# Reworked schedule of second-half K and V ring loads around the boundary between the two attention passes, on the SP and Pool queues

A Trainium2 kernel in raw Bass for eight cores, reviewed for correctness before it was run.

## The reference

~~~python
import numpy as np
import jax
import jax.numpy as jnp
def _softmax(x, axis=-1):
    return jax.nn.softmax(x, axis=axis)
def _gelu(x):
    return jax.nn.gelu(x, approximate=True)
def _silu(x):
    return jax.nn.silu(x)
def _sigmoid(x):
    return jax.nn.sigmoid(x)
def _layernorm(x, axis=-1, eps=1e-5):
    m = jnp.mean(x, axis=axis, keepdims=True)
    v = jnp.var(x, axis=axis, keepdims=True)
    return (x - m) / jnp.sqrt(v + eps)
def _scatter_add(tgt, idx, src, axis=0):
    return tgt.at[idx].add(src)
def _segment_sum(src, seg, n):
    return jax.ops.segment_sum(src, seg, n)
kernel_name = 'mk_macaron_d1_jaxref_2048_02b817'
def setup_inputs(seed: int = 0):
    np.random.seed(seed)
    _w = jnp.asarray
    def _L0_attn_setup():
        import jax, jax.numpy as jnp
        import numpy as np
        HIDDEN = 2048
        NUM_HEADS = 16
        HEAD_DIM = 128
        WINDOW = 1024
        ROPE_THETA = 10000.0
        B, L = (1, 4096)
        def _apply_rotary(x, cos, sin):
            d2 = x.shape[-1] // 2
            x1, x2 = (x[..., :d2], x[..., d2:])
            return jnp.concatenate([x1 * cos - x2 * sin, x2 * cos + x1 * sin], axis=-1)
        key = jax.random.key(seed)
        k0, k1, k2, k3, k4 = jax.random.split(key, 5)
        s = 1.0 / np.sqrt(HIDDEN)
        return {'hidden_states': jax.random.normal(k0, (B, L, HIDDEN), dtype=jnp.float32), 'wq': jax.random.normal(k1, (HIDDEN, NUM_HEADS * HEAD_DIM), dtype=jnp.float32) * s, 'wk': jax.random.normal(k2, (HIDDEN, NUM_HEADS * HEAD_DIM), dtype=jnp.float32) * s, 'wv': jax.random.normal(k3, (HIDDEN, NUM_HEADS * HEAD_DIM), dtype=jnp.float32) * s, 'wo': jax.random.normal(k4, (NUM_HEADS * HEAD_DIM, HIDDEN), dtype=jnp.float32) * s}
    _L0_attn_in = _L0_attn_setup()
    def _L0_ffn_setup():
        import jax, jax.numpy as jnp
        import numpy as np
        TOP_K = 2
        SCALING = 32.0 / 16.0
        key = jax.random.key(seed)
        k1, k2, k3, k4 = jax.random.split(key, 4)
        B, S, D = (4, 2048, 2048)
        E, R = (8, 16)
        x = jax.random.normal(k1, (B, S, D), dtype=jnp.float32)
        gate_w = jax.random.normal(k2, (E, D), dtype=jnp.float32) * 0.02
        lora_A = jax.random.normal(k3, (E, R, D), dtype=jnp.float32) * 0.02
        lora_B = jax.random.normal(k4, (E, D, R), dtype=jnp.float32) * 0.02
        return {'x': x, 'gate_w': gate_w, 'lora_A': lora_A, 'lora_B': lora_B}
    _L0_ffn_in = _L0_ffn_setup()
    _d = {
        "L0_attn_hidden_states": _L0_attn_in["hidden_states"],
        "L0_attn_wq": _L0_attn_in["wq"],
        "L0_attn_wk": _L0_attn_in["wk"],
        "L0_attn_wv": _L0_attn_in["wv"],
        "L0_attn_wo": _L0_attn_in["wo"],
        "L0_ffn_gate_w": _L0_ffn_in["gate_w"],
        "L0_ffn_lora_A": _L0_ffn_in["lora_A"],
        "L0_ffn_lora_B": _L0_ffn_in["lora_B"],
    }
    _x0 = _d["L0_attn_hidden_states"]
    _d["L0_attn_hidden_states"] = jax.random.normal(jax.random.fold_in(jax.random.key(seed), 1), (4, 4096, 2048), dtype=_x0.dtype)
    del _x0
    return _d
def reference(L0_attn_hidden_states, L0_attn_wq, L0_attn_wk, L0_attn_wv, L0_attn_wo, L0_ffn_gate_w, L0_ffn_lora_A, L0_ffn_lora_B):
    def _L0_attn_ref(hidden_states, wq, wk, wv, wo):
        import jax, jax.numpy as jnp
        import numpy as np
        HIDDEN = 2048
        NUM_HEADS = 16
        HEAD_DIM = 128
        WINDOW = 1024
        ROPE_THETA = 10000.0
        B, L = (1, 4096)
        def _apply_rotary(x, cos, sin):
            d2 = x.shape[-1] // 2
            x1, x2 = (x[..., :d2], x[..., d2:])
            return jnp.concatenate([x1 * cos - x2 * sin, x2 * cos + x1 * sin], axis=-1)
        Bsz, Ln, _ = hidden_states.shape
        dtype = hidden_states.dtype
        scale = HEAD_DIM ** (-0.5)
        def split_heads(x):
            return x.reshape(Bsz, Ln, NUM_HEADS, HEAD_DIM).transpose(0, 2, 1, 3)
        q = split_heads(hidden_states @ wq)
        k = split_heads(hidden_states @ wk)
        v = split_heads(hidden_states @ wv)
        inv_freq = 1.0 / ROPE_THETA ** (jnp.arange(0, HEAD_DIM, 2, dtype=jnp.float32) / HEAD_DIM)
        pos = jnp.arange(Ln, dtype=jnp.float32)
        freqs = pos[:, None] * inv_freq[None, :]
        cos = jnp.cos(freqs).astype(dtype)
        sin = jnp.sin(freqs).astype(dtype)
        q = _apply_rotary(q, cos, sin)
        k = _apply_rotary(k, cos, sin)
        q_pos = jnp.arange(Ln)[:, None]
        k_pos = jnp.arange(Ln)[None, :]
        valid = (k_pos > q_pos - WINDOW) & (k_pos <= q_pos)
        neg = jnp.finfo(dtype).min
        attn = jnp.einsum('bhqd,bhkd->bhqk', q, k) * scale
        attn = jnp.where(valid, attn, neg)
        attn = jax.nn.softmax(attn, axis=-1)
        out = jnp.einsum('bhqk,bhkd->bhqd', attn, v)
        out = out.transpose(0, 2, 1, 3).reshape(Bsz, Ln, NUM_HEADS * HEAD_DIM)
        return out @ wo
    def _L0_ffn_ref(x, gate_w, lora_A, lora_B):
        import jax, jax.numpy as jnp
        import numpy as np
        TOP_K = 2
        SCALING = 32.0 / 16.0
        D = x.shape[-1]
        xf = x.reshape(-1, D)
        T = xf.shape[0]
        E = gate_w.shape[0]
        probs = jax.nn.softmax(xf @ gate_w.T, axis=-1)
        w, sel = jax.lax.top_k(probs, TOP_K)
        w = w / jnp.sum(w, axis=-1, keepdims=True)
        combine = jnp.zeros((T, E), dtype=xf.dtype).at[jnp.arange(T)[:, None], sel].add(w)
        h = jnp.einsum('td,erd->ter', xf, lora_A)
        out = jnp.einsum('ter,te,eor->to', h, combine, lora_B) * SCALING
        return out.reshape(x.shape[:-1] + (out.shape[-1],))
    x = L0_attn_hidden_states
    x = x + 0.5 * _L0_ffn_ref(_layernorm(x, axis=-1), L0_ffn_gate_w, L0_ffn_lora_A, L0_ffn_lora_B)
    x = x + _L0_attn_ref(_layernorm(x, axis=-1), L0_attn_wq, L0_attn_wk, L0_attn_wv, L0_attn_wo)
    x = x + 0.5 * _L0_ffn_ref(_layernorm(x, axis=-1), L0_ffn_gate_w, L0_ffn_lora_A, L0_ffn_lora_B)
    return x
~~~

## The kernel before

This version deadlocked:

~~~text
DeadlockException: Deadlock detected!
simulate(): machine quiescent with 5 timeline(s) still parked — deadlock:
  core 0 I-17535: parked on SemWait { wait: SyncWait { sync_type: semaphore, id: 170, ant_name: Some("t_p1"), wait_mode: sem_ge_imm, wait_value: Some(528), wait_reg: None }, receive_overhead_ns: 12 }
  core 0 I-27604: parked on SemWait { wait: SyncWait { sync_type: semaphore, id: 201, ant_name: Some("s_mm"), wait_mode: sem_ge_imm, wait_value: Some(103), wait_reg: None }, receive_overhead_ns: 11 }
  core 0 I-32733: parked on SemWait { wait: SyncWait { sync_type: semaphore, id: 170, ant_name: Some("t_p1"), wait_mode: sem_ge_imm, wait_value: Some(528), wait_reg: None }, receive_overhead_ns: 4 }
  core 0 I-35855: parked on SemWait { wait: SyncWait { sync_type: semaphore, id: 170, ant_name: Some("t_p1"), wait_mode: sem_ge_imm, wait_value: Some(528), wait_reg: None }, receive_overhead_ns: 8 }
  core 0 I-38868: parked on SemWait { wait: SyncWait { sync_type: semaphore, id: 201, ant_name: Some("s_mm"), wait_mode: sem_ge_imm, wait_value: Some(104), wait_reg: None }, receive_overhead_ns: 0 }
  Core 0: PE waits for SP, SP waits for PE.
  The program has branches, so an instruction said to be still to come may never run.
[cut]
~~~

Parts that the change does not touch are left out, as marked.

~~~python
import numpy as np
import ml_dtypes
import concourse.bass as bass
import concourse.mybir as mybir
from concourse.bass_utils import run_bass_kernel_spmd
from concourse.bass import AP
from collections import namedtuple
from contextlib import ExitStack
F32 = mybir.dt.float32
BF16 = mybir.dt.bfloat16
U8 = mybir.dt.uint8
U32 = mybir.dt.uint32
AX = mybir.AxisListType.X
ALU = mybir.AluOpType
AF = mybir.ActivationFunctionType
BSZ, SEQ, D = 4, 4096, 2048
NH, HD, WIN = 16, 128, 1024
NCH = 16
SCALE_Q = float(128.0 ** -0.5)
NEG = -1.0e30
ER = 128
GAW = 8 + ER
G = 5
RING = 16
PTB = 7
PTW = 1280
QORD = (2, 3, 0, 1)
MAXT, MAXQ = 22, 18
Role = namedtuple("Role", "NT OFF NQ")
ROLES = (Role(18, 0, 18), Role(22, 8, 14))
FIRST = (0, 18)
def own_rows(core):
    r = core % 2
    return core // 2, FIRST[r] * 128, ROLES[r].NQ * 128
def bf(x):
    return np.asarray(x, dtype=ml_dtypes.bfloat16)
def _rope_tables(positions):
    ntiles = len(positions) // 128
# ... lines 39 to 41 left out
    s = (-np.sin(fr)).reshape(ntiles, 128, 64).transpose(1, 0, 2).reshape(128, ntiles * 64)
    return np.ascontiguousarray(c, np.float32), np.ascontiguousarray(s, np.float32)
def _host_prepare(x, wq, wk, wv, wo, gate_w, lora_A, lora_B):
    r_, c_ = np.arange(128)[:, None], np.arange(128)[None, :]
# ... lines 46 to 59 left out
    for b in range(BSZ):
        for r in range(2):
            R = ROLES[r]
            t0 = FIRST[r] - R.OFF
            xe = np.zeros((MAXT, 128, D), np.float32)
            xe[0:R.NT] = x[b, t0 * 128:(t0 + R.NT) * 128].reshape(R.NT, 128, D)
            c2, s2 = _rope_tables(t0 * 128 + np.arange(MAXT * 128))
            in_maps.append(dict(shared, x_ext=xe, c2=c2, s2=s2,
                                role=np.array([[r]], np.uint32)))
    return in_maps
SEMS = (
    "ld_cst", "eps", "ld_tab", "ld_ga", "ld_bs", "ld_x0", "ld_x1",
# ... lines 72 to 86 left out
class Kern:
    def __init__(self, nc, ctx):
        self.nc = nc
        dt = lambda n, s, d, k: nc.dram_tensor(n, s, d, kind=k).ap()
# ... lines 91 to 114 left out
        sb = lambda n, s, d: ctx.enter_context(nc.sbuf_tensor(n, s, d))
# ... lines 116 to 167 left out
        self.ps = ctx.enter_context(nc.psum_tensor("ps_all", [128, 4096], F32))
        self.S = Sems(*[ctx.enter_context(nc.semaphore(n)) for n in SEMS])
        S = self.S
# ... lines 171 to 187 left out
    def bank(self, b, c0=0, c1=512):
        return self.ps[:, b * 512 + c0:b * 512 + c1]
    def ring_k(self, m, n, h):
        a = self.w2[:, (m % RING) * 1024 + h * 128:(m % RING) * 1024 + h * 128 + 128]
        return AP(a.tensor, a.offset, [list(a.ap[0]), [1024, n], [1, 128]])
    def ring_v(self, m, h):
        o = (RING + m % RING) * 1024 + h * 128
        return self.w2[:, o:o + 128]
    def w(self, t, qd, c):
        return t[:, qd * 8192 + c * 512:qd * 8192 + c * 512 + 512]
class Count:
    def __init__(self, sem):
# ... lines 200 to 205 left out
def k_unit(R, t, qd):
    if t < G:
        return qd * G + t
    if t < R.NT - 4:
        return 8 * t + qd
    return 8 * (R.NT - 4) + 4 * (t - (R.NT - 4)) + qd
def v_unit(R, t, qd):
    if t < G:
        return 4 * G + qd * G + t
    if t < R.NT - 4:
        return 8 * t + 4 + qd
    return 8 * (R.NT - 4) + 16 + 4 * (t - (R.NT - 4)) + qd
def kv_order(t, qd):
    return qd * G + t if t < G else 4 * t + qd
def ln1(f):
    return 2 * f if f else 1
def ln2(R, f):
    return 2 * f + 3 if f < R.NT - 1 else 2 * R.NT
def masked(R, a):
    b1 = max(0, min(a, R.NQ) - max(0, 8 - R.OFF))
    b2 = max(0, a - R.NQ - max(0, 8 - R.OFF))
    return 8 * (b1 + b2)
def tile_of(R, a):
    ph, i = divmod(a, R.NQ)
    e = i + R.OFF
    full = e >= 8
    kv = list(range(e - 7, e + 1)) if full else list(range(0, e + 1))
    return ph, e, kv, full
def last_use(R, m):
    ph, t = divmod(m, R.NT)
    return ph * R.NQ + min(t + 8, R.NT - 1) - R.OFF
def o_left(e, K, R, quad):
    if quad < 2 * R.NQ:
        e.wait_ge(K.o_st[quad % 3], 16 * (quad // 3 + 1))
    else:
        e.wait_ge(K.o_t[quad % 3], 16 * len(range(2 * R.NQ + (quad - 2 * R.NQ) % 3, quad + 1, 3)))
def pe_gate(e, K, F, bank, xnT):
    S = K.S
# ... lines 244 to 250 left out
def pe_gate_a(e, K, f):
    S = K.S
# ... lines 253 to 257 left out
def pe_y01_a(e, K, f):
    S = K.S
# ... lines 260 to 263 left out
def pe_y23_a(e, K, f):
    S = K.S
# ... lines 266 to 269 left out
def pe_unit(e, K, r, t, qd, w, ld):
    S = K.S
# ... lines 272 to 325 left out
def pe_q(e, K, i, k, c0, c1):
    S = K.S
# ... lines 328 to 338 left out
def pe_scores(e, K, R, a, h):
    S = K.S
    ph, et, kv, full = tile_of(R, a)
    n = 8 * a + h
    base = ph * R.NT
    if h == 0:
        for m in range(max(0, base + et - 3), base + et + 1):
            e.wait_ge(K.ld_k[m % 4], 16 * (m // 4 + 1))
        if ph == 0:
            e.wait_ge(S.t_q0, 16 * (a + 1))
        else:
            e.wait_ge(S.t_qs, 16 * (a - R.NQ + 1))
    if h == 4 and ph == 0:
        e.wait_ge(S.t_q1, 16 * (a + 1))
    if n >= 2:
        e.wait_ge(S.a_exp, n - 1)
    q = K.qT[a % 2][:, h * 128:(h + 1) * 128]
    reg = K.ps[:, (n % 2) * 1024:(n % 2) * 1024 + 1024]
    nplain = 8 if full else len(kv) - 1
    b = 0
    while b < nplain:
        m = base + kv[b]
        r = min(4 - b % 4, nplain - b, RING - m % RING)
        x = e.matmul(reg[:, b * 128:(b + r) * 128].rearrange("p (r k) -> p r k", k=128), q,
                     K.ring_k(m, r, h), start=True, stop=True)
        b += r
    if full:
        if n >= 1:
            e.wait_ge(S.a_max, n)
        x = e.matmul(K.bank(4, (n % 4) * 128, (n % 4) * 128 + 128), q,
                     K.ring_k(base + et - 8, 1, h)[:, 0, :], start=True, stop=True)
    else:
        reg = reg[:, b * 128:(b + 1) * 128]
        e.matmul(reg, K.id_sb[:], K.mc_sb[:], start=True, stop=False)
        x = e.matmul(reg, q, K.ring_k(base + et, 1, h)[:, 0, :], start=False, stop=True)
    x.then_inc(S.s_mm, 1)
def pe_av(e, K, R, a, pr):
    S = K.S
    ph, et, kv, full = tile_of(R, a)
    base = ph * R.NT
    if pr == 0:
        for m in range(max(0, base + et - 3), base + et + 1):
# ... lines 381 to 388 left out
    for h in (2 * pr, 2 * pr + 1):
# ... lines 390 to 395 left out
        for b in range(len(kv)):
            col = 9 if (full and b == 7) else b
            x = e.matmul(out, pT[:, col * 128:(col + 1) * 128], K.ring_v(base + kv[b], h),
                         start=(b == 0), stop=(not full and b == len(kv) - 1))
        if full:
            x = e.matmul(out, pT[:, 1024:1152], K.ring_v(base + et - 8, h),
                         start=False, stop=True)
    x.then_inc(S.av_mm, 1)
def pe_phase_b1(e, K, R):
    S = K.S
# ... lines 406 to 442 left out
def pe_o(e, K, R, i, qd, c0, c1):
    S = K.S
# ... lines 445 to 461 left out
def pe_phase_b2(e, K, R):
    S = K.S
    for i in range(R.NQ + 3):
# ... lines 465 to 467 left out
        F = R.NT + i - 3
# ... lines 469 to 529 left out
def dve_aggr(e, K, L):
    S = K.S
    e.wait_ge(S.ln_st, 4 * L + 4)
    e.bn_aggr(K.mv[L % 2][:], K.stat[L % 2][:]).then_inc(S.ln_var, 1)
def dve_ln(e, K, L, xu, out):
    S = K.S
# ... lines 536 to 541 left out
def dve_ln1(e, K, f):
    S = K.S
# ... lines 544 to 547 left out
def dve_ln2(e, K, R, f):
    S = K.S
# ... lines 550 to 553 left out
def dve_gates(e, K, own, F, lg, hh):
    S = K.S
# ... lines 556 to 584 left out
def dve_y(e, K, F, s, xu, bank):
    S = K.S
# ... lines 587 to 589 left out
def dve_rope(e, K, r, t, src):
    S = K.S
# ... lines 592 to 650 left out
def dve_rope_q(e, K, R, i, k):
    g = 4 * i + k
    e.wait_ge(K.S.q_ev, g + 1)
    dve_rope(e, K, 4 * R.NT + g, i + R.OFF, K.q_sb[QORD[k]])
def dve_max(e, K, R, a, h):
    S = K.S
    ph, et, kv, full = tile_of(R, a)
    n = 8 * a + h
    e.wait_ge(S.s_mm, n + 1)
# ... lines 660 to 667 left out
def dve_rcp(e, K, quad):
    S = K.S
# ... lines 670 to 693 left out
def dve_o(e, K, R, i, qd):
    S = K.S
# ... lines 696 to 703 left out
def dve_phase_b2(e, K, R, own):
    S = K.S
    for i in range(R.NQ + 3):
# ... lines 707 to 709 left out
        F = R.NT + i - 3
# ... lines 711 to 734 left out
        if o2:
            dve_o(e, K, R, i - 2, 3)
            L = 2 * R.NT + i - 2
# ... lines 738 to 754 left out
def act_rstd(e, K, L):
    S = K.S
# ... lines 757 to 762 left out
def act_ge(e, K, F):
    S = K.S
    e.wait_ge(S.g_dl, F + 1)
    e.activation(K.ge[:], K.gdl[:, 0:1], AF.Exp).then_inc(S.g_ge, 1)
def act_k(e, K, R, t, qd):
    S = K.S
# ... lines 769 to 773 left out
def act_v(e, K, R, t, qd):
    S = K.S
# ... lines 776 to 829 left out
def act_q(e, K, R, i, k):
    S = K.S
    g, qd = 4 * i + k, QORD[k]
    if i >= 1:
        e.wait_ge((S.t_q0, S.t_q1, S.st_q0, S.st_q1)[qd], 16 * i)
    else:
        e.wait_ge(K.st_k[qd], 16 * R.NT)
    e.wait_ge(S.q_mm, g + 1)
    e.activation(K.q_sb[qd], K.bank(5 + g % 2), AF.Copy, scale=SCALE_Q).then_inc(S.q_ev, 1)
def act_exp(e, K, R, a, h):
    S = K.S
    ph, et, kv, full = tile_of(R, a)
    n, w = 8 * a + h, 128 * len(kv)
    e.wait_ge(S.a_max, n + 1)
# ... lines 844 to 847 left out
                 accum_out=K.sums[:, n % 16:n % 16 + 1]).then_inc(S.a_exp, 1)
def act_av(e, K, R, quad):
    S = K.S
    e.wait_ge(S.av_mm, 2 * quad + 2)
    e.wait_ge(S.a_rcp, quad + 1)
    if quad >= 3:
        o_left(e, K, R, quad - 3)
    for j in range(4):
        c = 4 * (quad % 4) + j
        i = e.activation(K.o_sb[quad % 3][:, j * 128:(j + 1) * 128],
                         K.bank(7, j * 128, (j + 1) * 128), AF.Copy, scale=K.rcp[:, c:c + 1])
    i.then_inc(S.av_ev, 1)
def act_phase_b1(e, K, R):
    for d in range(4):
        e.wait_ge(K.st_v[d], 16 * R.NT)
    for i in range(2):
        for k in range(4):
            act_q(e, K, R, i, k)
    for a in range(R.NQ):
        q = a + 2 < R.NQ
        for h in range(8):
            act_exp(e, K, R, a, h)
            if h in (1, 3, 5, 7) and q:
                act_q(e, K, R, a + 2, h // 2)
            if h == 2 and a >= 1:
                act_av(e, K, R, 2 * a - 1)
            if h == 6:
                act_av(e, K, R, 2 * a)
def act_ln3(e, K, R, j):
    S = K.S
    L = 2 * R.NT + j
    act_rstd(e, K, L)
    e.wait_ge(S.ln_rstd, L + 1)
    e.activation(K.nmr[:], K.mv[L % 2][:, 0:1], AF.Copy,
                 scale=K.rstd[L % 2][:, 0:1]).then_inc(S.ln_nm, 1)
    e.wait_ge(S.ln_nm, j + 1)
    if j >= 1:
        e.wait_ge(S.t_x3, 16 * j)
    e.activation(K.x3, K.xu[j % 2][:], AF.Identity, bias=K.nmr[:, 0:1],
                 scale=K.rstd[L % 2][:, 0:1]).then_inc(S.x3_ap, 1)
def act_phase_b2(e, K, R):
    S = K.S
    for i in range(R.NQ + 3):
        a = R.NQ + i
        att = i < R.NQ
        o2 = 0 <= i - 2 < R.NQ
        ffn = 0 <= i - 3 < R.NQ
        if att:
            act_exp(e, K, R, a, 0)
        if ffn:
            act_ge(e, K, R.NT + i - 3)
        if att:
            act_exp(e, K, R, a, 1)
            act_exp(e, K, R, a, 2)
        if i <= R.NQ:
            act_av(e, K, R, 2 * a - 1)
        if att:
            act_exp(e, K, R, a, 3)
        if o2:
            act_ln3(e, K, R, i - 2)
        if att:
            act_exp(e, K, R, a, 4)
            act_exp(e, K, R, a, 5)
            act_exp(e, K, R, a, 6)
            act_av(e, K, R, 2 * a)
            act_exp(e, K, R, a, 7)
        if o2:
            e.wait_ge(S.g_mm, R.NT + i - 1)
            if ffn:
                e.wait_ge(S.g_ch, R.NT + i - 2)
            e.activation(K.g_sb[:], K.bank(7, 0, GAW), AF.Copy).then_inc(S.g_cp, 1)
def load_quarter(e, wd, dst, qd, sem):
    e.dma_start(out=dst[:, qd * 8192:(qd + 1) * 8192].rearrange("p (c w) -> p c w", c=NCH),
                in_=wd[:, qd * 512:(qd + 1) * 512].rearrange("(c p) w -> p c w", p=128)
                ).then_inc(sem, 16)
def cast_piece(e, K, j):
    wd, wb, sem = (K.wqd, K.wqb, K.S.cast_q) if j < 16 else (K.wod, K.wob, K.S.cast_o)
    qd, g = divmod(j % 16, 4)
    e.dma_start(out=wb[qd][:, g * 4:(g + 1) * 4, :],
                in_=wd[g * 512:(g + 1) * 512, qd * 512:(qd + 1) * 512].rearrange(
                    "(c p) w -> p c w", p=128)).then_inc(sem, 16)
def load_cast(e, wb, dst, qd, sem):
    e.dma_start(out=dst[:, qd * 8192:(qd + 1) * 8192].rearrange("p (c w) -> p c w", c=NCH),
                in_=wb[qd]).then_inc(sem, 16)
def pool_st_k(e, K, t, qd):
    o = kv_order(t, qd)
    e.wait_ge(K.S.rope, o + 1)
    e.dma_start(out=K.ks[t][:, qd * 512:(qd + 1) * 512], in_=K.k_sb[o % 4]).then_inc(K.st_k[o % 4], 16)
def pool_st_v(e, K, R, t, qd):
    o = kv_order(t, qd)
    e.wait_ge(K.S.kv_ev, v_unit(R, t, qd) + 1)
    e.dma_start(out=K.vs[t][:, qd * 512:(qd + 1) * 512], in_=K.v_sb[o % 4]).then_inc(K.st_v[o % 4], 16)
def pool_st_u(e, K, R, f):
    if f >= R.OFF:
        e.wait_ge(K.S.y_add, 4 * f + 4)
        e.dma_start(out=K.us[f - R.OFF], in_=K.xu[f % 2][:]).then_inc(K.st_u[f % 2], 16)
def pool_st_un(e, K, R, f):
    if f >= R.OFF:
        e.wait_ge(K.S.t_un, 16 * (f + 1))
        e.dma_start(out=K.unTs[f - R.OFF], in_=K.unT[f % G]).then_inc(K.st_un[f % G], 16)
def pool_phase_a(e, K, R):
    S = K.S
    e.memset(K.eps[:], 1e-5).then_inc(S.eps, 1)
    e.dma_start(out=K.gA_sb[:].rearrange("p (c w) -> p c w", c=NCH),
                in_=K.gAd.rearrange("(c p) w -> p c w", p=128)).then_inc(S.ld_ga, 16)
    e.dma_start(out=K.bs_sb[:], in_=K.bsd[:]).then_inc(S.ld_bs, 16)
    load_quarter(e, K.wkd, K.w1, 0, K.ld_wk[0])
    e.dma_start(out=K.c2_sb[:], in_=K.c2d[:]).then_inc(S.ld_tab, 16)
    e.dma_start(out=K.s2_sb[:], in_=K.s2d[:]).then_inc(S.ld_tab, 16)
    for qd in range(1, 4):
        load_quarter(e, K.wkd, K.w1, qd, K.ld_wk[qd])
    for qd in range(4):
        load_quarter(e, K.wvd, K.w2, qd, K.ld_wv[qd])
    for f in range(2):
        pool_st_u(e, K, R, f)
        pool_st_un(e, K, R, f)
    for t in range(G):
        f = t + 2
        if f < G:
            pool_st_u(e, K, R, f)
            pool_st_un(e, K, R, f)
        pool_st_k(e, K, t, 0)
    for qd in range(1, 4):
        for t in range(G):
            pool_st_k(e, K, t, qd)
    for qd in range(4):
        for t in range(G):
            pool_st_v(e, K, R, t, qd)
            if qd == 1 and t == 4:
                pool_st_u(e, K, R, G)
    pool_st_un(e, K, R, G)
    pool_st_u(e, K, R, G + 1)
    pool_st_un(e, K, R, G + 1)
    j = 0
    for t in range(G, R.NT):
        f = t + 2
        front = f < R.NT
        mid = t < R.NT - 4
        pool_st_k(e, K, t, 0)
        if mid and j < 32:
            cast_piece(e, K, j)
            j += 1
        pool_st_k(e, K, t, 1)
        if front:
            pool_st_u(e, K, R, f)
        pool_st_k(e, K, t, 2)
        if mid and j < 32:
            cast_piece(e, K, j)
            j += 1
        pool_st_k(e, K, t, 3)
        if mid:
            pool_st_v(e, K, R, t, 0)
        if front:
            pool_st_un(e, K, R, f)
        if mid:
            if j < 32:
                cast_piece(e, K, j)
                j += 1
            pool_st_v(e, K, R, t, 1)
            pool_st_v(e, K, R, t, 2)
            if j < 32:
                cast_piece(e, K, j)
                j += 1
            pool_st_v(e, K, R, t, 3)
    e.wait_ge(S.kv_mm, k_unit(R, R.NT - 1, 3) + 1)
    e.wait_ge(S.cast_q, 256)
    for qd in QORD:
        load_cast(e, K.wqb, K.w1, qd, K.ld_wq[qd])
    for t in range(R.NT - 4, R.NT):
        for qd in range(4):
            pool_st_v(e, K, R, t, qd)
def pool_v_load(e, K, R, m):
    S = K.S
    ph, t = divmod(m, R.NT)
    if m >= 4:
        e.wait_ge(K.ld_v[m % 4], 16 * (m // 4))
    if m >= RING:
        e.wait_ge(S.av_mm, 4 * (last_use(R, m - RING) + 1))
    o = (RING + m % RING) * 1024
    e.dma_start(out=K.w2[:, o:o + 1024],
                in_=K.vs[t][:, ph * 1024:ph * 1024 + 1024]).then_inc(K.ld_v[m % 4], 16)
def pool_mask(e, K, R, n):
    S = K.S
    a, h = divmod(n, 8)
    ph, et, kv, full = tile_of(R, a)
    e.wait_ge(K.t_p[n % 3], 16 * (n // 3 + 1))
    if full:
        pT = K.pT[n % PTB]
        e.tensor_tensor(pT[:, 1024:1152], pT[:, 896:1024], K.mwt_sb[:], ALU.mult).then_inc(S.pm, 1)
        e.tensor_tensor(pT[:, 1152:1280], pT[:, 896:1024], K.mct_sb[:], ALU.mult).then_inc(S.pm, 1)
def pool_st_q(e, K, R, i, k):
    qd = QORD[k]
    e.wait_ge(K.S.rope, 4 * R.NT + 4 * i + k + 1)
    e.dma_start(out=K.qs[i][:, (qd - 2) * 512:(qd - 1) * 512],
                in_=K.q_sb[qd]).then_inc((K.S.st_q0, K.S.st_q1)[qd - 2], 16)
def pool_st_o(e, K, quad):
    e.wait_ge(K.S.av_ev, quad + 1)
    i, j = divmod(quad, 2)
    e.dma_start(out=K.os[i][:, j * 512:(j + 1) * 512],
                in_=K.o_sb[quad % 3]).then_inc(K.o_st[quad % 3], 16)
def loads_before(R, a):
    if a == R.NQ - 2:
        return range(R.NT, R.NT + R.OFF + 1)
    b, ph = (a + 2, 0) if a < R.NQ - 2 else (a + 2 - R.NQ, 1)
    return range(ph * R.NT + b + R.OFF, ph * R.NT + b + R.OFF + 1) if b < R.NQ else ()
def late(R, m):
    return m >= RING and last_use(R, m - RING) == R.NQ - 1
def pool_phase_b1(e, K, R):
    S = K.S
    e.wait_ge(S.ld_cst, 80)
    e.wait_ge(S.kv_mm, 8 * R.NT)
    for d in range(4):
        e.wait_ge(K.st_v[d], 16 * R.NT)
    pool_st_q(e, K, R, 0, 0)
    pool_st_q(e, K, R, 0, 1)
    for m in range(R.OFF + 2):
        pool_v_load(e, K, R, m)
    pool_st_q(e, K, R, 1, 0)
    pool_st_q(e, K, R, 1, 1)
    for a in range(R.NQ):
        q = a + 2 < R.NQ
        for h in range(8):
            if h == 4:
                for m in loads_before(R, a):
                    if not late(R, m):
                        pool_v_load(e, K, R, m)
            if h == 0 and a == R.NQ - 2:
                e.wait_ge(S.q_mm, 4 * R.NQ)
                e.wait_ge(S.cast_o, 256)
                for qd in range(4):
                    load_cast(e, K.wob, K.w1, qd, K.ld_wo[qd])
            if h == 3 and a >= 1:
                pool_st_o(e, K, 2 * a - 1)
            if h == 3 and q:
                pool_st_q(e, K, R, a + 2, 0)
            if h == 5 and q:
                pool_st_q(e, K, R, a + 2, 1)
            if h == 7:
                pool_st_o(e, K, 2 * a)
            if 8 * a + h >= 2:
                pool_mask(e, K, R, 8 * a + h - 2)
def pool_st_y(e, K, R, i, s):
    e.wait_ge(K.S.y_add, 4 * (R.NT + i) + s + 1)
    e.dma_start(out=K.yd[i][:, s * 512:(s + 1) * 512],
                in_=K.xu[i % 2][:, s * 512:(s + 1) * 512]).then_inc(K.st_y[s], 16)
def pool_phase_b2(e, K, R):
    for i in range(R.NQ + 3):
        a = R.NQ + i
        ffn = 0 <= i - 3 < R.NQ
        for h in range(8):
            if h == 4 and i < R.NQ:
                for m in loads_before(R, a):
                    pool_v_load(e, K, R, m)
            if h == 3 and i == 0:
                pool_st_o(e, K, 2 * R.NQ - 1)
                for m in range(R.NT, R.NT + R.OFF + 2):
                    if late(R, m):
                        pool_v_load(e, K, R, m)
            if h == 3 and ffn:
                pool_st_y(e, K, R, i - 3, 0)
            if h == 4 and ffn:
                pool_st_y(e, K, R, i - 3, 1)
                pool_st_y(e, K, R, i - 3, 2)
            if h == 5 and ffn:
                pool_st_y(e, K, R, i - 3, 3)
            if 8 * a + h - 2 < 16 * R.NQ:
                pool_mask(e, K, R, 8 * a + h - 2)
    for s in range(4):
        e.wait_ge(K.st_y[s], 16 * R.NQ)
def sp_t(e, out, in_, nb, sem):
    e.dma_start_transpose(out=out.rearrange("p (c q) -> p c q", c=nb), in_=in_).then_inc(sem, 16)
def sp_phase_a(e, K, R):
    S = K.S
    e.dma_start(out=K.xu[0][:], in_=K.xd[0]).then_inc(S.ld_x0, 16)
    e.dma_start(out=K.xu[1][:], in_=K.xd[1]).then_inc(S.ld_x1, 16)
    for dst, src in ((K.id_sb, K.idd), (K.mc_sb, K.mcd), (K.sel_sb, K.seld),
                     (K.mwt_sb, K.mwtd), (K.mct_sb, K.mctd)):
        e.dma_start(out=dst[:], in_=src[:]).then_inc(S.ld_cst, 16)
    e.wait_ge(S.ln_ap, 1)
    sp_t(e, K.xnT, K.xn[0], NCH, S.t_xn)
    for f in range(R.NT):
        e.wait_ge(S.g_ch, f + 1)
        if f >= 1:
            e.wait_ge(S.y_mm, 4 * f)
        sp_t(e, K.chT[:], K.ch[:], 1, S.t_ch)
        if f + 1 < R.NT:
            e.wait_ge(S.ln_ap, ln1(f + 1))
            e.wait_ge(S.g_mm, f + 1)
            sp_t(e, K.xnT, K.xn[0], NCH, S.t_xn)
        e.wait_ge(S.ln_ap, ln2(R, f))
        if f >= G:
            e.wait_ge(S.kv_mm, v_unit(R, f - G, 3) + 1)
            if f - G >= R.OFF:
                e.wait_ge(K.st_un[f % G], 16 * len(range(max(R.OFF, f % G) + (f - max(R.OFF, f % G)) % G, f, G)))
        sp_t(e, K.unT[f % G], K.xn[1], NCH, S.t_un)
        if f + 2 < R.NT:
            if f >= R.OFF:
                e.wait_ge(K.st_u[f % 2], 16 * ((f - R.OFF) // 2 + 1))
            e.dma_start(out=K.xu[f % 2][:], in_=K.xd[f + 2]).then_inc(K.ld_x[f % 2], 16)
def sp_k_load(e, K, R, m):
    S = K.S
    ph, t = divmod(m, R.NT)
    if m >= 4:
        e.wait_ge(K.ld_k[m % 4], 16 * (m // 4))
    if m >= RING:
        e.wait_ge(S.s_mm, 8 * (last_use(R, m - RING) + 1))
    o = (m % RING) * 1024
    sp_t(e, K.w2[:, o:o + 1024], K.ks[t][:, ph * 1024:ph * 1024 + 1024], 8, K.ld_k[m % 4])
def sp_un_load(e, K, i):
    S = K.S
    if i >= 2:
        e.wait_ge(S.q_mm, 4 * (i - 1))
    e.dma_start(out=K.unTB[i % 2], in_=K.unTs[i]).then_inc(K.ld_un[i % 2], 16)
def sp_q(e, K, R, i, qd):
    S = K.S
    e.wait_ge(S.rope, 4 * R.NT + 4 * i + QORD.index(qd) + 1)
    if i >= 2:
        e.wait_ge(S.s_mm, 8 * (i - 1))
    sp_t(e, K.qT[i % 2][:, qd * 512:(qd + 1) * 512], K.q_sb[qd], 4, (S.t_q0, S.t_q1)[qd])
def sp_p(e, K, R, a, h):
    S = K.S
    ph, et, kv, full = tile_of(R, a)
    n, nb = 8 * a + h, len(kv)
    e.wait_ge(S.a_exp, n + 1)
    if n >= PTB:
        e.wait_ge(S.av_mm, (n - PTB) // 2 + 1)
    sp_t(e, K.pT[n % PTB][:, 0:128 * nb], K.p[n % 3][:, 0:128 * nb], nb, K.t_p[n % 3])
def sp_qs(e, K, R, i):
    S = K.S
    a = R.NQ + i
    e.wait_ge(S.s_mm, 8 * (a - 1))
    e.wait_ge(S.st_q0, 16 * R.NQ)
    e.wait_ge(S.st_q1, 16 * R.NQ)
    sp_t(e, K.qT[a % 2], K.qs[i], 8, S.t_qs)
def sp_phase_b1(e, K, R):
    S = K.S
    e.wait_ge(S.t_xn, 16 * R.NT)
    e.wait_ge(S.t_un, 16 * R.NT)
    for d in range(G):
        e.wait_ge(K.st_un[d], 16 * len([f for f in range(R.OFF, R.NT) if f % G == d]))
    sp_un_load(e, K, 0)
    sp_un_load(e, K, 1)
    e.wait_ge(S.kv_mm, 8 * R.NT)
    for d in range(4):
        e.wait_ge(K.st_k[d], 16 * R.NT)
    for m in range(R.OFF + 2):
        sp_k_load(e, K, R, m)
    sp_q(e, K, R, 0, 0)
    sp_q(e, K, R, 0, 1)
    sp_un_load(e, K, 2)
    sp_q(e, K, R, 1, 0)
    sp_q(e, K, R, 1, 1)
    for a in range(R.NQ):
        for h in range(8):
            sp_p(e, K, R, a, h)
            if h == 0:
                for m in loads_before(R, a):
                    if not late(R, m):
                        sp_k_load(e, K, R, m)
                if 1 <= a and a + 1 < R.NQ:
                    sp_q(e, K, R, a + 1, 1)
                if a == R.NQ - 1:
                    sp_qs(e, K, R, 0)
            if h == 1 and a + 3 < R.NQ:
                sp_un_load(e, K, a + 3)
            if h == 7 and a + 2 < R.NQ:
                sp_q(e, K, R, a + 2, 0)
def sp_o(e, K, R, i, j):
    S = K.S
    quad = 2 * (R.NQ + i) + j
    e.wait_ge(S.av_ev, quad + 1)
    sp_t(e, K.oT[i % 2][:, 1024 + j * 512:1024 + (j + 1) * 512], K.o_sb[quad % 3], 4,
         K.o_t[quad % 3])
def sp_u(e, K, R, i, s):
    if i >= 2:
        e.wait_ge(K.st_y[s], 16 * (i - 1))
    e.dma_start(out=K.xu[i % 2][:, s * 512:(s + 1) * 512],
                in_=K.us[i][:, s * 512:(s + 1) * 512]).then_inc(K.ld_u[s], 16)
def sp_phase_b2(e, K, R):
    S = K.S
    for d in range(2):
        e.wait_ge(K.st_u[d], 16 * len([f for f in range(R.OFF, R.NT) if f % 2 == d]))
    for m in range(R.NT, R.NT + R.OFF + 2):
        if late(R, m):
            sp_k_load(e, K, R, m)
    for i in range(R.NQ + 3):
        a = R.NQ + i
        att = i < R.NQ
        o2, o1 = 0 <= i - 2 < R.NQ, 0 <= i - 1 < R.NQ
        ffn = 0 <= i - 3 < R.NQ
        for h in range(8):
            if att:
                sp_p(e, K, R, a, h)
            if h == 0:
                if att:
                    for m in loads_before(R, a):
                        sp_k_load(e, K, R, m)
                    if i + 1 < R.NQ:
                        sp_qs(e, K, R, i + 1)
                if ffn:
                    F = R.NT + i - 3
                    e.wait_ge(S.g_ch, F + 1)
                    e.wait_ge(S.y_mm, 4 * F)
                    sp_t(e, K.chT[:], K.ch[:], 1, S.t_ch)
            if h == 2 and o1:
                sp_o(e, K, R, i - 1, 1)
            if h == 3 and att:
                if i >= 2:
                    e.wait_ge(S.o_mm, 4 * (i - 1))
                if i == 0:
                    e.wait_ge(S.q_mm, 4 * R.NQ)
                    for d in range(3):
                        e.wait_ge(K.o_st[d], 16 * len(range(d, 2 * R.NQ, 3)))
                sp_t(e, K.oT[i % 2][:, 0:1024], K.os[i], 8, S.t_os)
            if h == 4:
                if o2:
                    e.wait_ge(S.x3_ap, i - 1)
                    if i >= 3:
                        e.wait_ge(S.g_mm, R.NT + i - 2)
                    sp_t(e, K.x3T, K.x3, NCH, S.t_x3)
                if o1:
                    sp_u(e, K, R, i - 1, 0)
            if h == 5 and o1:
                sp_u(e, K, R, i - 1, 1)
                sp_u(e, K, R, i - 1, 2)
            if h == 6 and att:
                sp_o(e, K, R, i, 0)
            if h == 6 and o1:
                sp_u(e, K, R, i - 1, 3)
def each_role(e, K, program):
    v = e.value_load(K.roled[0:1, 0:1])
    with e.If(v == 0):
        program(ROLES[0])
    with e.Else():
        program(ROLES[1])
def build():
    nc = bass.Bass("TRN2", target_bir_lowering=False)
    with ExitStack() as ctx:
        K = Kern(nc, ctx)
        blk = ctx.enter_context(nc.Block())
        @blk.tensor
        def _(e):
            def program(R):
                pe_phase_a(e, K, R)
                pe_phase_b1(e, K, R)
                pe_phase_b2(e, K, R)
            each_role(e, K, program)
        @blk.vector
        def _(e):
            def program(R):
                own = Count(K.S.g_dv)
                dve_phase_a(e, K, R, own)
                dve_phase_b1(e, K, R)
                dve_phase_b2(e, K, R, own)
            each_role(e, K, program)
        @blk.scalar
        def _(e):
            def program(R):
                act_phase_a(e, K, R)
                act_phase_b1(e, K, R)
                act_phase_b2(e, K, R)
            each_role(e, K, program)
        @blk.gpsimd
        def _(e):
            def program(R):
                pool_phase_a(e, K, R)
                pool_phase_b1(e, K, R)
                pool_phase_b2(e, K, R)
            each_role(e, K, program)
        @blk.sync
        def _(e):
            def program(R):
                sp_phase_a(e, K, R)
                sp_phase_b1(e, K, R)
                sp_phase_b2(e, K, R)
            each_role(e, K, program)
    return nc
def kernel(L0_attn_hidden_states, L0_attn_wq, L0_attn_wk, L0_attn_wv,
           L0_attn_wo, L0_ffn_gate_w, L0_ffn_lora_A, L0_ffn_lora_B):
    x = np.asarray(L0_attn_hidden_states, np.float32)
    in_maps = _host_prepare(x, L0_attn_wq, L0_attn_wk, L0_attn_wv, L0_attn_wo,
                            L0_ffn_gate_w, L0_ffn_lora_A, L0_ffn_lora_B)
    nc = build()
    res = run_bass_kernel_spmd(nc, in_maps, core_ids=list(range(8)))
    out = np.empty((BSZ, SEQ, D), np.float32)
    for c in range(8):
        b, row0, n = own_rows(c)
        y = np.asarray(res.results[c]["y"], np.float32).reshape(MAXQ * 128, D)
        out[b, row0:row0 + n, :] = y[0:n]
    return out
~~~

## The change

Each core makes two attention passes of eight heads, and both stream K and V tiles through a 16-slot ring. The change decides when the first tiles of the second pass are loaded by looking at the attention tile that last uses the slot to be overwritten. Slots free early enough are filled during tile NQ-2, those freed by tile NQ-2 during tile NQ-1, and those freed by the last tile between the passes. No load should then wait for the attention tile that its own queue is still feeding.

~~~diff
--- before.py
+++ after.py
@@ -1044,15 +1044,20 @@
     e.wait_ge(K.S.av_ev, quad + 1)
     i, j = divmod(quad, 2)
     e.dma_start(out=K.os[i][:, j * 512:(j + 1) * 512],
                 in_=K.o_sb[quad % 3]).then_inc(K.o_st[quad % 3], 16)
+def release(R, m):
+    return last_use(R, m - RING) if m >= RING else -1
 def loads_before(R, a):
+    second = range(R.NT, R.NT + R.OFF + 2)
     if a == R.NQ - 2:
-        return range(R.NT, R.NT + R.OFF + 1)
-    b, ph = (a + 2, 0) if a < R.NQ - 2 else (a + 2 - R.NQ, 1)
-    return range(ph * R.NT + b + R.OFF, ph * R.NT + b + R.OFF + 1) if b < R.NQ else ()
-def late(R, m):
-    return m >= RING and last_use(R, m - RING) == R.NQ - 1
+        return [m for m in second if release(R, m) <= a - 1]
+    if a == R.NQ - 1:
+        return [m for m in second if release(R, m) == a - 1]
+    b, ph = (a + 2, 0) if a < R.NQ else (a + 2 - R.NQ, 1)
+    return [ph * R.NT + b + R.OFF] if b < R.NQ else []
+def loads_between(R):
+    return [m for m in range(R.NT, R.NT + R.OFF + 2) if release(R, m) == R.NQ - 1]
 def pool_phase_b1(e, K, R):
     S = K.S
     e.wait_ge(S.ld_cst, 80)
     e.wait_ge(S.kv_mm, 8 * R.NT)
@@ -1068,10 +1073,9 @@
         q = a + 2 < R.NQ
         for h in range(8):
             if h == 4:
                 for m in loads_before(R, a):
-                    if not late(R, m):
-                        pool_v_load(e, K, R, m)
+                    pool_v_load(e, K, R, m)
             if h == 0 and a == R.NQ - 2:
                 e.wait_ge(S.q_mm, 4 * R.NQ)
                 e.wait_ge(S.cast_o, 256)
                 for qd in range(4):
@@ -1099,11 +1103,10 @@
                 for m in loads_before(R, a):
                     pool_v_load(e, K, R, m)
             if h == 3 and i == 0:
                 pool_st_o(e, K, 2 * R.NQ - 1)
-                for m in range(R.NT, R.NT + R.OFF + 2):
-                    if late(R, m):
-                        pool_v_load(e, K, R, m)
+                for m in loads_between(R):
+                    pool_v_load(e, K, R, m)
             if h == 3 and ffn:
                 pool_st_y(e, K, R, i - 3, 0)
             if h == 4 and ffn:
                 pool_st_y(e, K, R, i - 3, 1)
@@ -1201,10 +1204,9 @@
         for h in range(8):
             sp_p(e, K, R, a, h)
             if h == 0:
                 for m in loads_before(R, a):
-                    if not late(R, m):
-                        sp_k_load(e, K, R, m)
+                    sp_k_load(e, K, R, m)
                 if 1 <= a and a + 1 < R.NQ:
                     sp_q(e, K, R, a + 1, 1)
                 if a == R.NQ - 1:
                     sp_qs(e, K, R, 0)
@@ -1226,11 +1228,10 @@
 def sp_phase_b2(e, K, R):
     S = K.S
     for d in range(2):
         e.wait_ge(K.st_u[d], 16 * len([f for f in range(R.OFF, R.NT) if f % 2 == d]))
-    for m in range(R.NT, R.NT + R.OFF + 2):
-        if late(R, m):
-            sp_k_load(e, K, R, m)
+    for m in loads_between(R):
+        sp_k_load(e, K, R, m)
     for i in range(R.NQ + 3):
         a = R.NQ + i
         att = i < R.NQ
         o2, o1 = 0 <= i - 2 < R.NQ, 0 <= i - 1 < R.NQ
~~~

## The check

The check is the build for the chip, then a run in the instruction-level simulator with its race detector on. The run must end, and the outputs must be finite and agree with the reference within bounds. The ways it can end:

A. it passes
B. a data race: two accesses to the same memory (SBUF, PSUM or DRAM) that nothing orders, a PSUM bank conflict among them
C. a semaphore race: a wait that different increments can meet, or an increment or clear that is not ordered with a wait and can change what the wait sees
D. deadlock or hang: instructions wait on each other for ever, whether the build finds the cycle, the simulator stops, or the run times out
E. NaN or inf turns up in an output or on the way
F. wrong values: finite, but they differ from the reference by more than the check allows
G. a read of memory that was never written or still holds another tile's data, or an access out of bounds
H. the build refuses the kernel: no space, an operand or instruction that the hardware rules do not allow, or a check of the builder such as low-precision accumulation
I. the chip stops the program with an error

## The review, before the run

**Earlier stop.** Wait value 528 on `t_p1` is head n=97, which is tile 12, head 1. SP was parked on `s_mm >= 104 = 8*(12+1)`. Only role 1 (NT=22, OFF=8, NQ=14) gives this, at m=28 with `last_use(12)=12`. SP sat after `sp_p(12,0)` waiting for all of tile 12's scores, which need later `sp_p` calls.

**New lists, role 1.** `second` is 22..31. The releases are 6,7,8,9,10,11,12,13,13,13.
- Tile 12 loads 22..27, tile 13 loads 28, and `loads_between` loads 29, 30, 31.
- Tile 14 then loads 32, and the last load is 43 = 2*NT-1. Every m appears once, in ascending order.

**New lists, role 0** (NT=NQ=18, OFF=0). `second` is 18, 19 with releases 10 and 11. Both load at tile 16, nothing loads at 17 or between, and tile 18 takes 20.

**SP progress.**
- At tile a, `sp_p(a,0)` has already waited for `a_exp >= 8a+1`, so `s_mm >= 8a` holds. Release <= a-1 asks for at most 8a. Tile 12 asks for 96 and tile 13 for 104.
- `loads_between` asks for 112, and `sp_p(13,7)` has already passed `a_exp >= 112`.
- `sp_p(111)` needs `av_mm >= 53`, which is AV pair (13,0). The old park shows PE issuing pair (a,0) after scores (a,5). So PE's wait for K tiles 29 and 30 at scores (14,0) closes no cycle.

**Pool progress.**
- At h==4 the V loads ask for `av_mm` 48 at tile 12 and 52 at tile 13. `pool_st_o(2a-1)` at h==3 has already waited for `av_ev >= 2a`, and `act_av` gates that on `av_mm >= 4a`.
- Between passes 56 is needed. `pool_st_o(27)` runs first and implies it.
- Masks 110 and 111, which AV (13,3) needs, run at h=0 and 1, before that wait.
- AV (14,0) needs V tiles 29 and 30, and Pool issues them before `pool_mask(113)`. Nothing ahead of them needs AV (14,0).

**Ring overwrite.** Tile 13 reads m=13..21, while 22..28 fill slots 6..12. Slots 13..15 wait for release 13. In role 0, 18 and 19 fill slots 2 and 3, last read at tiles 10 and 11. The `s_mm` and `av_mm` waits order PE's reads before the DMA writes.

**DMA semaphores.** The Trainium skill's DMA page warns that two transfers in flight on one semaphore can meet a wait early. Here `ld_k[m % 4]` and `ld_v[m % 4]` are waited to `16*(m//4)` before each new load, so a lane holds one transfer. For m=31 that is 112, which is seven loads, 3..27. PE's wait on the last four lanes (27..30) covers 22..30 by the same chain.

**Neighbours at the boundary.**
- `sp_qs(0)` overwrites qT[0] after `s_mm >= 104`, so tile 12 is finished with it.
- For `o_sb`, 2*NQ=28 is 1 mod 3. Quad 30 reuses quad 27's buffer, and `o_left` asks for `o_st[0] >= 160`, exactly ten stores. Quad 31 waits for `o_t[1] >= 16`, its first transpose.
- All 28 `pool_st_o` calls match SP's 10/9/9 counts.
- The `masked` formula gives 8a for role 1, so the mask count continues cleanly.

**PSUM.** Score regions alternate on `n % 2` behind `a_exp`. Bank 4 waits for `a_max >= n`, so DVE has finished reading it. The change does not touch this. The Trainium skill's PSUM page makes any two engines in one bank and quadrant an error, and the role 1 boundary with full tiles keeps the same guards.

**Names, shapes, numerics.** `late` is gone from every place shown. Both loaders iterate lists, and tile addresses and widths are unchanged. Arithmetic is untouched.

**Least trusted place.** Role 1 from the stop inside tile 12 to the end of the second pass: the earlier run never reached it. `pe_phase_b1`, `pe_phase_b2` and `pe_o` are partly hidden there, `t_os` is one semaphore for all tiles, and no final values have been shown. Role 0 follows the same parametrised code, and no visible count breaks.

Chances: A 65%, B 7%, C 6%, D 9%, E 2%, F 7%, G 2%, H 1%, I 1%.

Forecast: A.

## The result

The version passed the check. It also gave the right result on a Trainium2 chip.

## Why

The version before the change decides most of this. It stopped with SP on `s_mm >= 104` and three timelines on `t_p1 >= 528`. The second value is 16*(97//3+1), so the missing transpose is n=97, which is tile 12, head 1.

In role 1, `loads_before` at tile 12 gave m=22..30, and `late` removed 29 and 30. Tile m=28 stayed, with `last_use(12)` = 12 and a wait for 8*13 = 104 scores. In SP's code this load comes after `sp_p(12,0)` and before `sp_p(12,1)`. The 104th score is tile 12, head 7. Another timeline was parked on `s_mm >= 103`, so PE had not finished n=102.

The message says PE waits for SP and SP for PE. PE needed the transpose of n=97, which stands behind SP's load. SP's load needed scores that stand behind PE's wait.

The label "core 0" does not name the role. In role 0 no SP wait for 104 comes before `sp_p(12,1)`, so the counts fit role 1 only.

**K loads now.** `release(R, m) <= a - 1` ends tile 12's list at m=27, whose wait is 96. Ahead of it on SP, `sp_p(12,0)` has passed `a_exp >= 97`. Through `a_max` and `s_mm` in `act_exp` and `dve_max`, that means 97 scores are done. Tile 13 loads 28 and asks for 104 after `a_exp >= 105`. `loads_between` loads 29, 30 and 31 and asks for 112 after `a_exp >= 112`. None of these waits needs anything later in SP's own code. Writing `<= a` would put m=28 back at tile 12 and restore the stop that was run.

**V loads now.** At h==4 of tiles 12 and 13 the largest waits are `av_mm` 48 and 52. At h==3 of the same tiles Pool has passed `pool_st_o(2a-1)`. `act_av` of that quad waits for `av_mm >= 4a`, the same 48 and 52. Between the passes `pool_st_o(27)` comes first and covers 56. The old list would have asked for 52 at tile 12, ahead of the masks for the later heads. SP stopped before Pool got there, so a second cycle on Pool is not run.

**No load lost or doubled.** In role 1 the pieces are 22..27, 28, 29..31, then 32..43 from tile 14 on. If 28 were dropped, `ld_k[0]` would never reach 128, which PE's scores for tile 14 wait for. If 28 appeared twice, the lane would count one transfer too many, and a later wait could pass early. Neither was run. In role 0, m=18 and 19 both load at tile 16, with releases 10 and 11.

**Ring slots.** Tile 13 reads m=13..21. Loads 22..28 fill slots 6..12, and slots 13..15 wait for tile 13 itself. The waits in `sp_k_load` and `pool_v_load` still guard every overwrite, so the change moved when a load is issued and not what protects it.

**Lane semaphores.** `e.wait_ge(K.ld_k[m % 4], 16 * (m // 4))` before each load keeps one transfer in flight per lane. The lists stay in ascending order, so that chain is unbroken.

The pass shows that the rest of the program also ends with right values under the race detector. It does not show how much slack each wait has. Parts of the PE, DVE and ACT order are left out, so for those the evidence is the pass itself.

## On a chip

On a chip the DMA engines may finish in another order, and the Trainium skill's page "DMA: Bandwidth & Descriptors" says that transfers sharing a semaphore can satisfy a wait before the older one has landed. The code's waits of `16 * (m // 4)` per lane remove that case for the ring loads, and the chip run here gave the right result.

## The review in hindsight

The forecast was right. The step that decided it was the SP count: "At tile a, `sp_p(a,0)` has already waited for `a_exp >= 8a+1`, so `s_mm >= 8a` holds. Release <= a-1 asks for at most 8a." It compares each new wait with what the same queue has already passed, and the review repeated that for Pool through `pool_st_o`.

There is one real gap. The review says "Only role 1 (NT=22, OFF=8, NQ=14) gives this" without meeting the label "core 0" in the message, while `own_rows` gives core 0 role 0. The claim holds, but it needed a line: in role 0 the SP waits for `s_mm >= 104` are in `sp_q(14, 0)`, after `sp_p(12,7)`, and later.

## What to carry to other kernels

When a load is moved earlier on an in-order queue, compare its wait value with what that queue has already waited for. If the wait can be met only through work that stands later on the same queue, it is a cycle. Do the count for every role or shape, since here the boundary is harmless in one role and stopped the other. Then check that the rewritten lists still cover every index once and in order, because per-lane semaphore counts depend on it.
